# A change to a kernel

A Trainium2 kernel in raw Bass. Each change is traced through the code before it is run; then its result is given, and at the end why.

## The inputs

The reference program's inputs, by name, type and shape:

~~~text
x: float32 [3125, 64]
src: int32 [100000]
dst: int32 [100000]
edge_attr_2: float32 [100000, 2]
L0_gnn_W1: float32 [9, 64, 64]
L0_gnn_root1: float32 [64, 64]
L0_gnn_b1: float32 [64]
L0_gnn_W2: float32 [9, 64, 64]
L0_gnn_root2: float32 [64, 64]
L0_gnn_b2: float32 [64]
~~~

## The kernel

This version passes the check below.

~~~python
import concourse.bass as bass
from concourse import mybir
from contextlib import ExitStack
def spline_gnn_program(nc, x, src, dst, attr, W1, root1, b1, W2, root2, b2, out):
    fp32 = mybir.dt.float32
    i32 = mybir.dt.int32
    ALU = mybir.AluOpType
    ACT = mybir.ActivationFunctionType
    AX = mybir.AxisListType.X
    DVE_ONLY = [mybir.EngineType.DVE]
    NODES, C = x.shape
    EDGES = src.shape[0]
    K = W1.shape[0]
    KH = (K + 1) // 2
    EPS = 1e-5
    P = 125
    T = EDGES // P
    U = 8
    LOOPS = T // (2 * U)
    NB = NODES // P
    ROWS = 100
    RG = T // ROWS
    W = 8
    WG = 100
    WINDOWS = -(-NODES // WG)
    NPAD = WINDOWS * WG
    FAR = 65536.0
    CB = 4
    CHUNKS = [(c, min(CB, NB - c)) for c in range(0, NB, CB)]
    LAYERS = [(W1, root1, b1), (W2, root2, b2)]
    assert T * P == EDGES and NB * P == NODES and LOOPS * 2 * U == T and RG * ROWS == T
    ctx = ExitStack()
    with ctx:
        def sb(name, shape, dt=fp32):
            return ctx.enter_context(nc.sbuf_tensor(name, shape, dt))
        def pb(name, shape):
            return ctx.enter_context(nc.psum_tensor(name, shape, fp32))
        def sem(name):
            return ctx.enter_context(nc.semaphore(name))
        h_dram = nc.dram_tensor("h_dram", (NODES, C), fp32, kind="Internal").ap()
        base_dram = nc.dram_tensor("base_dram", (T,), i32, kind="Internal").ap()
        src_i = sb("src_i", [ROWS, RG, P], i32)
        dst_i = sb("dst_i", [ROWS, RG, P], i32)
        attr_r = sb("attr_r", [ROWS, RG, P, 2])
        src_f = sb("src_f", [ROWS, RG, P])
        dst_f = sb("dst_f", [ROWS, RG, P])
        rel_f = sb("rel_f", [ROWS, RG, P])
        near_f = sb("near_f", [ROWS, RG, P])
        mark = sb("mark", [1, 1])
        base_f = sb("base_f", [ROWS, RG])
        base_i = sb("base_i", [ROWS, RG], i32)
        far_col = sb("far_col", [ROWS, 1])
        far_one = sb("far_one", [1, 1])
        flag_i = sb("flag_i", [1, 1], i32)
        base_row = sb("base_row", [1, T], i32)
        srcT = sb("srcT", [P, T])
        relT = sb("relT", [P, T])
        farT = sb("farT", [P, T])
        vT = sb("vT", [P, 2, T])
        quad = sb("quad", [P, 2, 3, T])
        basis = sb("basis", [P, T, 2 * KH])
        ident = sb("ident", [128, 128])
        iotaN = sb("iotaN", [P, NPAD], mybir.dt.int16)
        wst = [sb(f"wst{l}", [128, KH, C]) for l in range(2)]
        bias = [sb(f"bias{l}", [128, 1]) for l in range(2)]
        x_rows = sb("x_rows", [P, NB, C])
        h_rows = sb("h_rows", [P, NB, C])
        acc = sb("acc", [128, KH, NPAD])
        outT = sb("outT", [128, 2, CB * P])
        idx = sb("idx", [P, 2, U], i32)
        xg = sb("xg", [P, 2, U, C])
        hot = sb("hot", [P, 2, U, W])
        rhs = sb("rhs", [P, 2, U, 2 * KH, W])
        gen_idx = sb("gen_idx", [P, 1], i32)
        gen_x = sb("gen_x", [P, C])
        gen_hot = sb("gen_hot", [P, WG])
        gen_rhs = sb("gen_rhs", [P, 2 * KH, WG])
        ysum = sb("ysum", [P, NB])
        ysq = sb("ysq", [P, CB, C])
        yvar = sb("yvar", [P, NB])
        ystd = sb("ystd", [P, NB])
        yrstd = sb("yrstd", [P, NB])
        eps = sb("eps", [P, 1])
        ps_t = [pb(f"ps_t{i}", [128, 512]) for i in range(2)]
        ps_e = [pb(f"ps_e{i}", [128, 512]) for i in range(2)]
        ps_d = [pb(f"ps_d{i}", [128, 512]) for i in range(2)]
        ps_g = pb("ps_g", [128, 512])
        s_src = sem("s_src")
        s_dst = sem("s_dst")
        s_attr = sem("s_attr")
        s_x = sem("s_x")
        s_w = sem("s_w")
        s_const = sem("s_const")
        s_zero = sem("s_zero")
        s_rows = sem("s_rows")
        s_dve = sem("s_dve")
        s_tr = sem("s_tr")
        s_ev = [sem(f"s_ev{i}") for i in range(2)]
        s_base_w = sem("s_base_w")
        s_base_r = sem("s_base_r")
        s_far = sem("s_far")
        s_flagT = sem("s_flagT")
        s_flag = sem("s_flag")
        s_vT = sem("s_vT")
        s_basis = sem("s_basis")
        s_idx = [sem(f"s_idx{i}") for i in range(2)]
        s_gather = [sem(f"s_gather{i}") for i in range(2)]
        s_go = sem("s_go")
        s_hot = sem("s_hot")
        s_rhs = [sem(f"s_rhs{i}") for i in range(2)]
        s_mm = [sem(f"s_mm{i}") for i in range(2)]
        s_add = sem("s_add")
        s_acc = sem("s_acc")
        s_gi = [sem(f"s_gi{i}") for i in range(2)]
        s_gx = [sem(f"s_gx{i}") for i in range(2)]
        s_gh = [sem(f"s_gh{i}") for i in range(2)]
        s_gr = [sem(f"s_gr{i}") for i in range(2)]
        s_gm = [sem(f"s_gm{i}") for i in range(2)]
        s_ga = [sem(f"s_ga{i}") for i in range(2)]
        s_dense = sem("s_dense")
        s_relu = sem("s_relu")
        s_ht = sem("s_ht")
        s_hr = sem("s_hr")
        s_hd = sem("s_hd")
        s_clear = sem("s_clear")
        s_var = sem("s_var")
        s_std = sem("s_std")
        s_fin = sem("s_fin")
        s_out = sem("s_out")
        block = ctx.enter_context(nc.Block())
        rows_view = lambda a: a.rearrange("(r g p) -> r g p", r=ROWS, p=P)
        node_view = lambda a: a.rearrange("(j p) c -> p j c", p=P)
        HALF = RG // 2
        BATCHES = [(n, h) for n in ("src", "rel", "v0", "v1", "far") for h in range(2)] + \
                  [("x", c) for c in range(len(CHUNKS))]
        NBATCH = len(BATCHES)
        BASIS_READY = [sum(kind in ("v0", "v1") or n < 4 for n, (kind, _) in enumerate(BATCHES) if n % 2 == b)
                       for b in range(2)]
        @block.sync
        def _(sp):
            sp.dma_start(src_i[:], rows_view(src)).then_inc(s_src, 16)
            sp.dma_start(dst_i[:], rows_view(dst)).then_inc(s_dst, 16)
            sp.dma_start(attr_r[:], attr.rearrange("(r g p) v -> r g p v", r=ROWS, p=P)).then_inc(s_attr, 16)
            sp.dma_start(x_rows[:], node_view(x)).then_inc(s_x, 16)
            for l, (Wl, root, b) in enumerate(LAYERS):
                sp.dma_start(wst[l][0:C], Wl[0:KH].rearrange("k c o -> c k o")).then_inc(s_w, 16)
                sp.dma_start(wst[l][C:2 * C, 0:K - KH], Wl[KH:K].rearrange("k c o -> c k o")).then_inc(s_w, 16)
                sp.dma_start(wst[l][C:2 * C, K - KH], root).then_inc(s_w, 16)
                sp.dma_start(bias[l][C:2 * C, :], b.rearrange("(c o) -> c o", o=1)).then_inc(s_w, 16)
            sp.wait_ge(s_rows, 2)
            sp.dma_start(base_dram.rearrange("(r g) -> r g", r=ROWS), base_i[:]).then_inc(s_base_w, 16)
            sp.wait_ge(s_base_w, 16)
            sp.dma_start(base_row[:], base_dram.rearrange("(o t) -> o t", o=1)).then_inc(s_base_r, 16)
            for n, (c, m) in enumerate(CHUNKS):
                sp.wait_ge(s_hr, n + 1)
                sp.dma_start(node_view(h_dram)[:, c:c + m, :], h_rows[:, c:c + m, :]).then_inc(s_hd, 16)
            sp.wait_ge(s_hd, 16 * len(CHUNKS))
            sp.wait_ge(s_fin, 1)
            sp.dma_start(node_view(out), h_rows[:]).then_inc(s_out, 16)
            sp.wait_ge(s_out, 16)
        @block.gpsimd
        def _(pool):
            nc.gpsimd.memset(ident[:], 0.0).then_inc(s_zero, 1)
            pool.wait_ge(s_zero, 1)
            nc.gpsimd.affine_select(out=ident[:], in_=ident[:], compare_op=ALU.not_equal, fill=1.0, base=0,
                                    pattern=[[-1, 128]], channel_multiplier=1).then_inc(s_const, 1)
            nc.gpsimd.iota(iotaN[:], pattern=[[1, NPAD]], base=0, channel_multiplier=0,
                           allow_small_or_imprecise_dtypes=True).then_inc(s_const, 1)
            pool.wait_ge(s_flag, 1)
            general = pool.value_load(flag_i[0:1, 0:1], min_val=0, max_val=1)
            for l in range(2):
                table = (x, h_dram)[l]
                if l == 1:
                    for n, (c, m) in enumerate(CHUNKS):
                        pool.wait_ge(s_dense, n + 1)
                        nc.gpsimd.memset(acc[0:C, :, c * P:(c + m) * P], 0.0).then_inc(s_clear, 1)
                    pool.wait_ge(s_hd, 16 * len(CHUNKS))
                with pool.Fori(0, LOOPS) as i:
                    for h in range(2):
                        pool.wait_ge(s_idx[h], i + (l * LOOPS + 1))
                        pool.sem_inc(s_go, 1)
                        for u in range(U):
                            pool.indirect_dma_start(xg[:, h, u, :], None, table,
                                                    bass.IndirectOffsetOnAxis(idx[:, h, u:u + 1], 0),
                                                    ).then_inc(s_gather[h], 16)
                with pool.If(general):
                    with pool.Fori(0, T) as t:
                        pool.wait_ge(s_gi[l], t + 1)
                        pool.sem_inc(s_go, 1)
                        pool.indirect_dma_start(gen_x[:], None, table,
                                                bass.IndirectOffsetOnAxis(gen_idx[:, 0:1], 0),
                                                ).then_inc(s_gx[l], 16)
        def evacuate(eng, copy, n):
            kind, h = BATCHES[n]
            eng.wait_ge(s_tr, n + 1)
            if kind == "x":
                c, m = CHUNKS[h]
                i = copy(acc[C:2 * C, KH - 1, c * P:(c + m) * P], ps_t[n % 2][0:C, 0:m * P])
            else:
                to = {"src": srcT[:], "rel": relT[:], "far": farT[:], "v0": vT[:, 0], "v1": vT[:, 1]}[kind]
                tiles = to.rearrange("p (r g) -> p g r", g=RG)[:, h * HALF:(h + 1) * HALF, :]
                i = copy(tiles, ps_t[n % 2][0:P, 0:HALF * ROWS].rearrange("p (g r) -> p g r", g=HALF))
            i.then_inc(s_ev[n % 2], 1)
        @block.scalar
        def _(act):
            for n in range(NBATCH):
                evacuate(act, nc.scalar.copy, n)
            act.wait_ge(s_ev[0], (NBATCH + 1) // 2)
            act.wait_ge(s_flag, 1)
            general = act.value_load(flag_i[0:1, 0:1], min_val=0, max_val=1)
            act.wait_ge(s_w, 16 * 8)
            for l in range(2):
                with act.Fori(0, LOOPS) as i:
                    for h in range(2):
                        act.wait_ge(s_mm[h], i + (l * LOOPS + 1))
                        nc.scalar.copy(idx[:, h, :], srcT[:, bass.ds(i * (2 * U) + h * U, U)]).then_inc(s_idx[h], 1)
                with act.If(general):
                    with act.Fori(0, T) as t:
                        nc.scalar.copy(gen_idx[:], srcT[:, bass.ds(t, 1)]).then_inc(s_gi[l], 1)
                        act.wait_ge(s_gm[l], t * WINDOWS + WINDOWS)
                for n, (c, m) in enumerate(CHUNKS):
                    d = l * len(CHUNKS) + n
                    act.wait_ge(s_dense, d + 1)
                    if l == 0:
                        to = acc[C:2 * C, KH - 1, c * P:(c + m) * P]
                    else:
                        if n >= 2:
                            act.wait_ge(s_ht, d - 1)
                        to = outT[C:2 * C, n % 2, 0:m * P]
                    nc.scalar.activation(to, ps_d[n % 2][C:2 * C, 0:m * P], ACT.Relu,
                                         bias=bias[l][C:2 * C, :]).then_inc(s_relu, 1)
            act.wait_ge(s_var, 1)
            nc.scalar.activation(ystd[:], yvar[:], ACT.Sqrt, bias=eps[:], scale=1.0 / C).then_inc(s_std, 1)
        def turn_back(pe, l, n):
            c, m = CHUNKS[n]
            d = l * len(CHUNKS) + n
            pe.wait_ge(s_relu, d + 1)
            if d >= 2:
                pe.wait_ge(s_hr, d - 1)
            for j in range(m):
                cols = acc[C:2 * C, KH - 1, (c + j) * P:(c + j + 1) * P] if l == 0 \
                    else outT[C:2 * C, n % 2, j * P:(j + 1) * P]
                last = nc.tensor.transpose(ps_t[d % 2][0:P, j * C:(j + 1) * C], cols, ident[C:2 * C, C:2 * C])
            last.then_inc(s_ht, 1)
        @block.tensor
        def _(pe):
            for h in range(2):
                pe.sem_inc(s_mm[h], 1)
            pe.wait_ge(s_const, 1)
            for n, (kind, h) in enumerate(BATCHES):
                if n >= 2:
                    pe.wait_ge(s_ev[n % 2], n // 2)
                if kind == "src":
                    pe.wait_ge(s_rows, 1)
                elif kind == "rel":
                    pe.wait_ge(s_rows, 3)
                elif kind == "far":
                    pe.wait_ge(s_rows, 4)
                elif kind == "x":
                    pe.wait_ge(s_x, 16)
                else:
                    pe.wait_ge(s_attr, 16)
                if kind == "x":
                    c, m = CHUNKS[h]
                    for j in range(m):
                        last = nc.tensor.transpose(ps_t[n % 2][0:C, j * P:(j + 1) * P], x_rows[:, c + j, :],
                                                   ident[0:P, 0:P])
                else:
                    for j in range(HALF):
                        g = h * HALF + j
                        rows = {"src": src_f, "rel": rel_f, "far": dst_f}[kind][:, g, :] if kind[0] != "v" \
                            else attr_r[:, g, :, int(kind[1])]
                        last = nc.tensor.transpose(ps_t[n % 2][0:P, j * ROWS:(j + 1) * ROWS], rows,
                                                   ident[0:ROWS, 0:ROWS])
                last.then_inc(s_tr, 1)
            pe.wait_ge(s_far, 1)
            nc.tensor.transpose(ps_g[0:1, 0:ROWS], far_col[:], ident[0:ROWS, 0:ROWS]).then_inc(s_flagT, 1)
            pe.wait_ge(s_flag, 1)
            general = pe.value_load(flag_i[0:1, 0:1], min_val=0, max_val=1)
            pe.wait_ge(s_w, 16 * 8)
            for l in range(2):
                with pe.Fori(0, LOOPS) as i:
                    for h in range(2):
                        pe.wait_ge(s_rhs[h], i + (l * LOOPS + 1))
                        pe.wait_ge(s_gather[h], i * (16 * U) + (l * LOOPS + 1) * 16 * U)
                        for u in range(U):
                            for half in range(2):
                                last = nc.tensor.matmul(
                                    ps_e[h][half * C:(half + 1) * C, u * KH * W:(u + 1) * KH * W],
                                    xg[:, h, u, :], rhs[:, h, u, half * KH:(half + 1) * KH, :],
                                    start=True, stop=True)
                        last.then_inc(s_mm[h], 1)
                with pe.If(general):
                    with pe.Fori(0, T) as t:
                        with pe.Fori(0, WINDOWS) as w:
                            pe.wait_ge(s_gx[l], t * 16 + 16)
                            pe.wait_ge(s_gr[l], t * WINDOWS + w + 1)
                            for half in range(2):
                                last = nc.tensor.matmul(ps_g[half * C:(half + 1) * C, 0:KH * WG], gen_x[:],
                                                        gen_rhs[:, half * KH:(half + 1) * KH, :],
                                                        start=True, stop=True)
                            last.then_inc(s_gm[l], 1)
                pe.wait_ge(s_acc, l + 1)
                for n, (c, m) in enumerate(CHUNKS):
                    d = l * len(CHUNKS) + n
                    if d >= 2:
                        pe.wait_ge(s_relu, d - 1)
                    for k in range(KH):
                        last = nc.tensor.matmul(ps_d[n % 2][C:2 * C, 0:m * P], wst[l][:, k, :],
                                                acc[:, k, c * P:(c + m) * P], start=(k == 0), stop=(k == KH - 1))
                    last.then_inc(s_dense, 1)
                    if n:
                        turn_back(pe, l, n - 1)
                turn_back(pe, l, len(CHUNKS) - 1)
        @block.vector
        def _(dve):
            chain = [0]
            def link(ins):
                chain[0] += 1
                ins.then_inc(s_dve, 1)
                dve.wait_ge(s_dve, chain[0])
            nc.vector.memset(eps[:], EPS)
            dve.sem_inc(s_add, 1)
            nc.vector.memset(basis[:, :, K:2 * KH], 0.0)
            nc.vector.memset(acc[C:2 * C, KH - 1, NODES:NPAD], 0.0)
            nc.vector.memset(acc[0:C], 0.0)
            link(nc.vector.memset(acc[C:2 * C, 0:KH - 1], 0.0))
            dve.wait_ge(s_src, 16)
            nc.vector.tensor_copy(src_f[:], src_i[:]).then_inc(s_rows, 1)
            dve.wait_ge(s_dst, 16)
            link(nc.vector.tensor_copy(dst_f[:], dst_i[:]))
            link(nc.vector.tensor_reduce(base_f[:], dst_f[:], AX, ALU.min))
            nc.vector.tensor_copy(base_i[:], base_f[:]).then_inc(s_rows, 1)
            base_b = base_f[:].rearrange("r (g o) -> r g o", o=1).broadcast_to([ROWS, RG, P])
            nc.vector.tensor_tensor(rel_f[:], dst_f[:], base_b, ALU.subtract).then_inc(s_rows, 1)
            dve.wait_ge(s_rows, 3)
            nc.vector.tensor_reduce(far_col[:], rel_f[:].rearrange("r g p -> r (g p)"), AX, ALU.max).then_inc(s_far, 1)
            link(nc.vector.tensor_scalar(near_f[:], rel_f[:], float(W), FAR, ALU.is_lt, ALU.mult))
            nc.vector.tensor_tensor(dst_f[:], dst_f[:], near_f[:], ALU.add).then_inc(s_rows, 1)
            dve.wait_ge(s_flagT, 1)
            link(nc.vector.tensor_reduce(far_one[:], ps_g[0:1, 0:ROWS], AX, ALU.max))
            nc.vector.tensor_scalar(flag_i[:], far_one[:], float(W), None, ALU.is_ge).then_inc(s_flag, 1)
            dve.wait_ge(s_ev[0], BASIS_READY[0])
            dve.wait_ge(s_ev[1], BASIS_READY[1])
            link(nc.vector.scalar_tensor_tensor(quad[:, :, 2, :], vT[:], 0.5, vT[:], ALU.mult, ALU.mult))
            link(nc.vector.tensor_tensor(quad[:, :, 0, :], quad[:, :, 2, :], vT[:], ALU.subtract))
            link(nc.vector.scalar_tensor_tensor(quad[:, :, 1, :], quad[:, :, 0, :], 0.0, quad[:, :, 2, :],
                                                ALU.add, ALU.add))
            nc.vector.tensor_scalar(quad[:, :, 1, :], quad[:, :, 1, :], -1.0, 0.5, ALU.mult, ALU.add)
            link(nc.vector.tensor_scalar(quad[:, :, 0, :], quad[:, :, 0, :], 1.0, 0.5, ALU.mult, ALU.add))
            for i in range(3):
                k3 = basis[:, :, 3 * i:3 * i + 3].rearrange("p t k -> p k t")
                first = quad[:, 0, i:i + 1, :].broadcast_to([P, 3, T])
                last = nc.vector.tensor_tensor(k3, first, quad[:, 1, :, :], ALU.mult)
            link(last)
            dve.wait_ge(s_const, 2)
            dve.wait_ge(s_ev[0], (NBATCH + 1) // 2)
            dve.wait_ge(s_ev[1], NBATCH // 2)
            dve.wait_ge(s_base_r, 16)
            general = dve.value_load(flag_i[0:1, 0:1], min_val=0, max_val=1)
            for l in range(2):
                if l == 1:
                    dve.wait_ge(s_clear, 2 * len(CHUNKS))
                with dve.Fori(0, LOOPS) as i:
                    for h in range(2):
                        n0 = l * 2 * LOOPS + h
                        dve.wait_ge(s_mm[h], i + (l * LOOPS + 1))
                        rel = relT[:, bass.ds(i * (2 * U) + h * U, U)]
                        nc.vector.tensor_tensor(
                            hot[:, h], iotaN[:, 0:W].rearrange("p (o w) -> p o w", o=1).broadcast_to([P, U, W]),
                            rel.rearrange("p (u o) -> p u o", o=1).broadcast_to([P, U, W]), ALU.is_equal,
                        ).then_inc(s_hot, 1)
                        dve.wait_ge(s_hot, i * 2 + (n0 + 1))
                        b = basis[:, bass.ds(i * (2 * U) + h * U, U), :]
                        nc.vector.tensor_tensor(
                            rhs[:, h], b.rearrange("p u (k o) -> p u k o", o=1).broadcast_to([P, U, 2 * KH, W]),
                            hot[:, h].rearrange("p u (o w) -> p u o w", o=1).broadcast_to([P, U, 2 * KH, W]),
                            ALU.mult).then_inc(s_rhs[h], 1)
                    for h in range(2):
                        t0 = l * T + h * U
                        _, at = nc.values_load_multi_w_load_instructions(
                            base_row[0:1, bass.ds(i * (2 * U) + h * U, U)], engines=DVE_ONLY, min_val=0,
                            max_val=NODES - 1, skip_runtime_bounds_check_because="a destination is a node")
                        dve.wait_ge(s_mm[h], i + (l * LOOPS + 2))
                        for u in range(U):
                            dve.wait_ge(s_add, i * (2 * U) + (t0 + u + 1))
                            window = acc[:, :, bass.ds(at[u], W)]
                            part = ps_e[h][:, u * KH * W:(u + 1) * KH * W].rearrange("c (k w) -> c k w", w=W)
                            nc.vector.tensor_tensor(window, window, part, ALU.add).then_inc(s_add, 1)
                dve.wait_ge(s_add, (l + 1) * T + 1)
                with dve.If(general):
                    with dve.Fori(0, T) as t:
                        b = basis[:, bass.ds(t, 1), :].rearrange("p o k -> p (o k)")
                        with dve.Fori(0, WINDOWS) as w:
                            nc.vector.tensor_scalar(gen_hot[:], iotaN[:, bass.ds(w * WG, WG)],
                                                    farT[:, bass.ds(t, 1)], None, ALU.is_equal).then_inc(s_gh[l], 1)
                            dve.wait_ge(s_gh[l], t * WINDOWS + w + 1)
                            nc.vector.tensor_tensor(
                                gen_rhs[:], b.rearrange("p (k o) -> p k o", o=1).broadcast_to([P, 2 * KH, WG]),
                                gen_hot[:].rearrange("p (o w) -> p o w", o=1).broadcast_to([P, 2 * KH, WG]),
                                ALU.mult).then_inc(s_gr[l], 1)
                            dve.wait_ge(s_gm[l], t * WINDOWS + w + 1)
                            window = acc[:, :, bass.ds(w * WG, WG)]
                            nc.vector.tensor_tensor(
                                window, window, ps_g[:, 0:KH * WG].rearrange("c (k w) -> c k w", w=WG), ALU.add,
                            ).then_inc(s_ga[l], 1)
                            dve.wait_ge(s_ga[l], t * WINDOWS + w + 1)
                nc.vector.memset(mark[:], 0.0).then_inc(s_acc, 1)
                for n, (c, m) in enumerate(CHUNKS):
                    d = l * len(CHUNKS) + n
                    dve.wait_ge(s_ht, d + 1)
                    rows = ps_t[d % 2][0:P, 0:m * C].rearrange("p (j c) -> p j c", c=C)
                    y = h_rows[:, c:c + m, :]
                    if l == 0:
                        nc.vector.tensor_copy(y, rows).then_inc(s_hr, 1)
                        nc.vector.memset(acc[C:2 * C, 0:KH - 1, c * P:(c + m) * P], 0.0).then_inc(s_clear, 1)
                    else:
                        if n == 0:
                            dve.wait_ge(s_hd, 16 * len(CHUNKS))
                        nc.vector.tensor_tensor(y, rows, x_rows[:, c:c + m, :], ALU.add).then_inc(s_hr, 1)
                        dve.wait_ge(s_hr, d + 1)
                        spread = lambda a: a.rearrange("p (j o) -> p j o", o=1).broadcast_to([P, m, C])
                        link(nc.vector.tensor_reduce(ysum[:, c:c + m], y, AX, ALU.add))
                        link(nc.vector.tensor_scalar(ysum[:, c:c + m], ysum[:, c:c + m], -1.0 / C, None, ALU.mult))
                        link(nc.vector.tensor_tensor(y, y, spread(ysum[:, c:c + m]), ALU.add))
                        link(nc.vector.tensor_tensor(ysq[:, 0:m, :], y, y, ALU.mult))
                        link(nc.vector.tensor_reduce(yvar[:, c:c + m], ysq[:, 0:m, :], AX, ALU.add))
            nc.vector.memset(mark[:], 0.0).then_inc(s_var, 1)
            dve.wait_ge(s_std, 1)
            link(nc.vector.reciprocal(yrstd[:], ystd[:]))
            nc.vector.tensor_tensor(h_rows[:], h_rows[:],
                                    yrstd[:].rearrange("p (j o) -> p j o", o=1).broadcast_to([P, NB, C]),
                                    ALU.mult).then_inc(s_fin, 1)
_INS = ['x', 'src', 'dst', 'edge_attr_2', 'L0_gnn_W1', 'L0_gnn_root1', 'L0_gnn_b1', 'L0_gnn_W2', 'L0_gnn_root2',
        'L0_gnn_b2']
def kernel(**inputs):
    import numpy as _np
    import concourse.bacc as _bacc
    from concourse import mybir as _mybir
    from concourse.bass_utils import run_bass_kernel_spmd as _run
    nc = _bacc.Bacc("TRN2", target_bir_lowering=False, num_devices=1)
    arrays, args = {}, []
    for name in _INS:
        a = _np.ascontiguousarray(inputs[name])
        arrays[f"in_{name}_dram"] = a
        args.append(nc.dram_tensor(f"in_{name}_dram", a.shape, _mybir.dt.from_np(a.dtype), kind="ExternalInput").ap())
    out = nc.dram_tensor("out_0_dram", (3125, 64), _mybir.dt.float32, kind="ExternalOutput").ap()
    spline_gnn_program(nc, *args, out)
    r = _run(nc, [arrays], core_ids=[0])
    return r.results[0]["out_0_dram"]
~~~

## The check

Each version is built for the chip and then run in the instruction-level simulator with its race detector on. The run must end, and the outputs must be finite and agree with the reference within bounds. A version can fail by a data race, a semaphore race, a deadlock, NaN or inf, wrong values, a read of memory that it has not written, or a refusal by the build. The simulator fills memory that was never written with NaN and refuses most reads of bytes that still belong to an earlier tile.

## Change 1, to the kernel above

~~~diff
--- before.py
+++ after.py
@@ -4,6 +4,8 @@
 def spline_gnn_program(nc, x, src, dst, attr, W1, root1, b1, W2, root2, b2, out):
     fp32 = mybir.dt.float32
     i32 = mybir.dt.int32
+    i16 = mybir.dt.int16
+    bf16 = mybir.dt.bfloat16
     ALU = mybir.AluOpType
     ACT = mybir.ActivationFunctionType
     AX = mybir.AxisListType.X
@@ -15,8 +17,13 @@
     EPS = 1e-5
     P = 125
     T = EDGES // P
-    U = 8
-    LOOPS = T // (2 * U)
+    U = 4
+    G = 4
+    D = G - 1
+    BT = U * G
+    BODIES = T // BT
+    PAIRS = BODIES // 2
+    FIFTHS = 5
     NB = NODES // P
     ROWS = 100
     RG = T // ROWS
@@ -28,7 +35,7 @@
     CB = 4
     CHUNKS = [(c, min(CB, NB - c)) for c in range(0, NB, CB)]
     LAYERS = [(W1, root1, b1), (W2, root2, b2)]
-    assert T * P == EDGES and NB * P == NODES and LOOPS * 2 * U == T and RG * ROWS == T
+    assert T * P == EDGES and NB * P == NODES and PAIRS * 2 * BT == T and NB % FIFTHS == 0 and RG * ROWS == T
     ctx = ExitStack()
     with ctx:
         def sb(name, shape, dt=fp32):
@@ -38,15 +45,20 @@
         def sem(name):
             return ctx.enter_context(nc.semaphore(name))
         h_dram = nc.dram_tensor("h_dram", (NODES, C), fp32, kind="Internal").ap()
+        src16_dram = nc.dram_tensor("src16_dram", (EDGES,), i16, kind="Internal").ap()
         base_dram = nc.dram_tensor("base_dram", (T,), i32, kind="Internal").ap()
-        src_i = sb("src_i", [ROWS, RG, P], i32)
-        dst_i = sb("dst_i", [ROWS, RG, P], i32)
-        attr_r = sb("attr_r", [ROWS, RG, P, 2])
-        src_f = sb("src_f", [ROWS, RG, P])
-        dst_f = sb("dst_f", [ROWS, RG, P])
-        rel_f = sb("rel_f", [ROWS, RG, P])
-        near_f = sb("near_f", [ROWS, RG, P])
+        stage = sb("stage", [128, 8 * RG * P])
+        row_table = lambda n, m=1: stage[0:ROWS, n * RG * P:(n + m) * RG * P]
+        by_tile = lambda a: a.rearrange("r (g p) -> r g p", p=P)
+        src_i = by_tile(row_table(0).bitcast(i32))
+        dst_i = by_tile(row_table(1).bitcast(i32))
+        src_f = by_tile(row_table(2))
+        dst_f = by_tile(row_table(3))
+        rel_f = by_tile(row_table(4))
+        near_f = by_tile(row_table(5))
+        attr_r = row_table(6, 2).rearrange("r (g p v) -> r g p v", p=P, v=2)
         mark = sb("mark", [1, 1])
+        src_16 = sb("src_16", [ROWS, RG, P], i16)
         base_f = sb("base_f", [ROWS, RG])
         base_i = sb("base_i", [ROWS, RG], i32)
         far_col = sb("far_col", [ROWS, 1])
@@ -57,20 +69,25 @@
         relT = sb("relT", [P, T])
         farT = sb("farT", [P, T])
         vT = sb("vT", [P, 2, T])
-        quad = sb("quad", [P, 2, 3, T])
+        quad = stage[0:P, 0:2 * 3 * T].rearrange("p (v n t) -> p v n t", v=2, n=3)
         basis = sb("basis", [P, T, 2 * KH])
         ident = sb("ident", [128, 128])
-        iotaN = sb("iotaN", [P, NPAD], mybir.dt.int16)
+        iotaN = sb("iotaN", [P, NPAD], i16)
         wst = [sb(f"wst{l}", [128, KH, C]) for l in range(2)]
         bias = [sb(f"bias{l}", [128, 1]) for l in range(2)]
         x_rows = sb("x_rows", [P, NB, C])
         h_rows = sb("h_rows", [P, NB, C])
         acc = sb("acc", [128, KH, NPAD])
         outT = sb("outT", [128, 2, CB * P])
-        idx = sb("idx", [P, 2, U], i32)
-        xg = sb("xg", [P, 2, U, C])
-        hot = sb("hot", [P, 2, U, W])
-        rhs = sb("rhs", [P, 2, U, 2 * KH, W])
+        idx = sb("idx", [P, 2, D, U], i32)
+        xg = sb("xg", [P, G, U, C])
+        hot = sb("hot", [P, G, U, W])
+        rhs = sb("rhs", [P, G, U, 2 * KH, W])
+        src_b = sb("src_b", [P, 2, U * P], i16)
+        node_id = sb("node_id", [P, NB])
+        pick = stage[0:P, 0:NB * U * P // 2].bitcast(bf16).rearrange("p (j e) -> p j e", e=U * P)
+        parts = sb("parts", [P, NB, 3, C], bf16)
+        rest = sb("rest", [P, CB, C])
         gen_idx = sb("gen_idx", [P, 1], i32)
         gen_x = sb("gen_x", [P, C])
         gen_hot = sb("gen_hot", [P, WG])
@@ -82,9 +99,10 @@
         yrstd = sb("yrstd", [P, NB])
         eps = sb("eps", [P, 1])
         ps_t = [pb(f"ps_t{i}", [128, 512]) for i in range(2)]
-        ps_e = [pb(f"ps_e{i}", [128, 512]) for i in range(2)]
+        ps_e = [pb(f"ps_e{i}", [128, 512]) for i in range(G)]
         ps_d = [pb(f"ps_d{i}", [128, 512]) for i in range(2)]
-        ps_g = pb("ps_g", [128, 512])
+        ps_g = ps_e[D]
+        ps_p = ps_t + ps_d
         s_src = sem("s_src")
         s_dst = sem("s_dst")
         s_attr = sem("s_attr")
@@ -104,11 +122,17 @@
         s_vT = sem("s_vT")
         s_basis = sem("s_basis")
         s_idx = [sem(f"s_idx{i}") for i in range(2)]
-        s_gather = [sem(f"s_gather{i}") for i in range(2)]
+        s_gather = [sem(f"s_gather{i}") for i in range(D)]
+        s_src16 = sem("s_src16")
+        s_src_b = [sem(f"s_src_b{i}") for i in range(2)]
+        s_pick = sem("s_pick")
+        s_used = sem("s_used")
+        s_picked = sem("s_picked")
+        s_parts = sem("s_parts")
         s_go = sem("s_go")
         s_hot = sem("s_hot")
-        s_rhs = [sem(f"s_rhs{i}") for i in range(2)]
-        s_mm = [sem(f"s_mm{i}") for i in range(2)]
+        s_rhs = [sem(f"s_rhs{i}") for i in range(G)]
+        s_mm = [sem(f"s_mm{i}") for i in range(G)]
         s_add = sem("s_add")
         s_acc = sem("s_acc")
         s_gi = [sem(f"s_gi{i}") for i in range(2)]
@@ -131,16 +155,15 @@
         rows_view = lambda a: a.rearrange("(r g p) -> r g p", r=ROWS, p=P)
         node_view = lambda a: a.rearrange("(j p) c -> p j c", p=P)
         HALF = RG // 2
-        BATCHES = [(n, h) for n in ("src", "rel", "v0", "v1", "far") for h in range(2)] + \
+        BATCHES = [(n, h) for n in ("src", "rel", "far", "v0", "v1") for h in range(2)] + \
                   [("x", c) for c in range(len(CHUNKS))]
         NBATCH = len(BATCHES)
-        BASIS_READY = [sum(kind in ("v0", "v1") or n < 4 for n, (kind, _) in enumerate(BATCHES) if n % 2 == b)
-                       for b in range(2)]
+        TABLES = 5 * 2
         @block.sync
         def _(sp):
-            sp.dma_start(src_i[:], rows_view(src)).then_inc(s_src, 16)
-            sp.dma_start(dst_i[:], rows_view(dst)).then_inc(s_dst, 16)
-            sp.dma_start(attr_r[:], attr.rearrange("(r g p) v -> r g p v", r=ROWS, p=P)).then_inc(s_attr, 16)
+            sp.dma_start(src_i, rows_view(src)).then_inc(s_src, 16)
+            sp.dma_start(dst_i, rows_view(dst)).then_inc(s_dst, 16)
+            sp.dma_start(attr_r, attr.rearrange("(r g p) v -> r g p v", r=ROWS, p=P)).then_inc(s_attr, 16)
             sp.dma_start(x_rows[:], node_view(x)).then_inc(s_x, 16)
             for l, (Wl, root, b) in enumerate(LAYERS):
                 sp.dma_start(wst[l][0:C], Wl[0:KH].rearrange("k c o -> c k o")).then_inc(s_w, 16)
@@ -151,10 +174,31 @@
             sp.dma_start(base_dram.rearrange("(r g) -> r g", r=ROWS), base_i[:]).then_inc(s_base_w, 16)
             sp.wait_ge(s_base_w, 16)
             sp.dma_start(base_row[:], base_dram.rearrange("(o t) -> o t", o=1)).then_inc(s_base_r, 16)
+            sp.wait_ge(s_rows, 5)
+            sp.dma_start(src16_dram.rearrange("(r g p) -> r g p", r=ROWS, p=P), src_16[:]).then_inc(s_src16, 16)
+            sp.wait_ge(s_src16, 16)
+            def load_sources(slot, body):
+                edges = src16_dram.rearrange("(o e) -> o e", o=1)[:, bass.ds(body * (BT * P) + D * U * P, U * P)]
+                sp.dma_start(src_b[:, slot, :], edges.broadcast_to([P, U * P])).then_inc(s_src_b[slot], 16)
+            def load_loop(l):
+                with sp.Fori(0, PAIRS - 1) as j:
+                    for b in range(2):
+                        sp.wait_ge(s_pick, j * (2 * FIFTHS) + FIFTHS * (l * BODIES + b + 1))
+                        load_sources(b, j * 2 + (b + 2))
+            for b in range(2):
+                load_sources(b, b)
+            load_loop(0)
+            for b in range(2):
+                sp.wait_ge(s_pick, FIFTHS * (BODIES + b - 1))
+                load_sources(b, b)
             for n, (c, m) in enumerate(CHUNKS):
                 sp.wait_ge(s_hr, n + 1)
                 sp.dma_start(node_view(h_dram)[:, c:c + m, :], h_rows[:, c:c + m, :]).then_inc(s_hd, 16)
             sp.wait_ge(s_hd, 16 * len(CHUNKS))
+            load_loop(1)
+            sp.wait_ge(s_pick, FIFTHS * (2 * BODIES - 1))
+            load_sources(0, 0)
+            sp.wait_ge(s_src_b[0], 16 * (BODIES + 1))
             sp.wait_ge(s_fin, 1)
             sp.dma_start(node_view(out), h_rows[:]).then_inc(s_out, 16)
             sp.wait_ge(s_out, 16)
@@ -166,6 +210,8 @@
                                     pattern=[[-1, 128]], channel_multiplier=1).then_inc(s_const, 1)
             nc.gpsimd.iota(iotaN[:], pattern=[[1, NPAD]], base=0, channel_multiplier=0,
                            allow_small_or_imprecise_dtypes=True).then_inc(s_const, 1)
+            nc.gpsimd.iota(node_id[:], pattern=[[P, NB]], base=0, channel_multiplier=1,
+                           allow_small_or_imprecise_dtypes=True).then_inc(s_const, 1)
             pool.wait_ge(s_flag, 1)
             general = pool.value_load(flag_i[0:1, 0:1], min_val=0, max_val=1)
             for l in range(2):
@@ -175,14 +221,17 @@
                         pool.wait_ge(s_dense, n + 1)
                         nc.gpsimd.memset(acc[0:C, :, c * P:(c + m) * P], 0.0).then_inc(s_clear, 1)
                     pool.wait_ge(s_hd, 16 * len(CHUNKS))
-                with pool.Fori(0, LOOPS) as i:
-                    for h in range(2):
-                        pool.wait_ge(s_idx[h], i + (l * LOOPS + 1))
-                        pool.sem_inc(s_go, 1)
-                        for u in range(U):
-                            pool.indirect_dma_start(xg[:, h, u, :], None, table,
-                                                    bass.IndirectOffsetOnAxis(idx[:, h, u:u + 1], 0),
-                                                    ).then_inc(s_gather[h], 16)
+                with pool.Fori(0, PAIRS) as j:
+                    for b in range(2):
+                        for g in range(D):
+                            if g == 0:
+                                pool.wait_ge(s_idx[b], j + (l * PAIRS + 1))
+                            pool.wait_ge(s_mm[g], j * 2 + (l * BODIES + b + 1))
+                            pool.sem_inc(s_go, 1)
+                            for u in range(U):
+                                pool.indirect_dma_start(xg[:, g, u, :], None, table,
+                                                        bass.IndirectOffsetOnAxis(idx[:, b, g, u:u + 1], 0),
+                                                        ).then_inc(s_gather[g], 16)
                 with pool.If(general):
                     with pool.Fori(0, T) as t:
                         pool.wait_ge(s_gi[l], t + 1)
@@ -209,11 +258,28 @@
             act.wait_ge(s_flag, 1)
             general = act.value_load(flag_i[0:1, 0:1], min_val=0, max_val=1)
             act.wait_ge(s_w, 16 * 8)
+            def place_indices(slot, body):
+                tiles = srcT[:, bass.ds(body * BT, D * U)].rearrange("p (g u) -> p g u", u=U)
+                nc.scalar.copy(idx[:, slot], tiles).then_inc(s_idx[slot], 1)
+            def keep_picked(body):
+                act.wait_ge(s_used, body * FIFTHS + FIFTHS)
+                act.wait_ge(s_mm[D], body + 1)
+                for u in range(U):
+                    last = nc.scalar.copy(xg[:, D, u, :], ps_p[u][0:P, 0:C])
+                last.then_inc(s_picked, 1)
+            for b in range(2):
+                place_indices(b, b)
             for l in range(2):
-                with act.Fori(0, LOOPS) as i:
-                    for h in range(2):
-                        act.wait_ge(s_mm[h], i + (l * LOOPS + 1))
-                        nc.scalar.copy(idx[:, h, :], srcT[:, bass.ds(i * (2 * U) + h * U, U)]).then_inc(s_idx[h], 1)
+                with act.Fori(0, PAIRS - 1) as j:
+                    for b in range(2):
+                        keep_picked(j * 2 + (l * BODIES + b))
+                        act.wait_ge(s_mm[D - 1], j * 2 + (l * BODIES + b + 2))
+                        place_indices(b, j * 2 + (b + 2))
+                for b in range(2):
+                    keep_picked((l + 1) * BODIES - 2 + b)
+                    if l == 0:
+                        act.wait_ge(s_mm[D - 1], BODIES + b)
+                        place_indices(b, b)
                 with act.If(general):
                     with act.Fori(0, T) as t:
                         nc.scalar.copy(gen_idx[:], srcT[:, bass.ds(t, 1)]).then_inc(s_gi[l], 1)
@@ -244,8 +310,9 @@
             last.then_inc(s_ht, 1)
         @block.tensor
         def _(pe):
-            for h in range(2):
-                pe.sem_inc(s_mm[h], 1)
+            for g in range(G):
+                pe.sem_inc(s_mm[g], 1)
+            pe.sem_inc(s_picked, 1)
             pe.wait_ge(s_const, 1)
             for n, (kind, h) in enumerate(BATCHES):
                 if n >= 2:
@@ -279,17 +346,44 @@
             general = pe.value_load(flag_i[0:1, 0:1], min_val=0, max_val=1)
             pe.wait_ge(s_w, 16 * 8)
             for l in range(2):
-                with pe.Fori(0, LOOPS) as i:
-                    for h in range(2):
-                        pe.wait_ge(s_rhs[h], i + (l * LOOPS + 1))
-                        pe.wait_ge(s_gather[h], i * (16 * U) + (l * LOOPS + 1) * 16 * U)
+                if l == 1:
+                    pe.wait_ge(s_hr, len(CHUNKS))
+                    pe.wait_ge(s_relu, len(CHUNKS))
+                pe.wait_ge(s_parts, (l + 1) * len(CHUNKS))
+                with pe.Fori(0, BODIES) as i:
+                    def pick_fifth(q):
+                        pe.wait_ge(s_pick, i * FIFTHS + (l * BODIES * FIFTHS + q + 1))
+                        if q == 0:
+                            pe.wait_ge(s_picked, i + (l * BODIES + 1))
+                        for j in range(q * NB // FIFTHS, (q + 1) * NB // FIFTHS):
+                            for u in range(U):
+                                for n in range(3):
+                                    last = nc.tensor.matmul(
+                                        ps_p[u][0:P, 0:C], pick[:, j, u * P:(u + 1) * P], parts[:, j, n, :],
+                                        start=(j == 0 and n == 0), stop=(j == NB - 1 and n == 2))
+                        last.then_inc(s_used, 1)
+                    def multiply(g):
+                        pe.wait_ge(s_rhs[g], i + (l * BODIES + 1))
+                        if g < D:
+                            pe.wait_ge(s_gather[g], i * (16 * U) + (l * BODIES + 1) * 16 * U)
+                        else:
+                            pe.wait_ge(s_picked, i + (l * BODIES + 2))
                         for u in range(U):
                             for half in range(2):
                                 last = nc.tensor.matmul(
-                                    ps_e[h][half * C:(half + 1) * C, u * KH * W:(u + 1) * KH * W],
-                                    xg[:, h, u, :], rhs[:, h, u, half * KH:(half + 1) * KH, :],
+                                    ps_e[g][half * C:(half + 1) * C, u * KH * W:(u + 1) * KH * W],
+                                    xg[:, g, u, :], rhs[:, g, u, half * KH:(half + 1) * KH, :],
                                     start=True, stop=True)
-                        last.then_inc(s_mm[h], 1)
+                        last.then_inc(s_mm[g], 1)
+                    pick_fifth(0)
+                    multiply(0)
+                    pick_fifth(1)
+                    pick_fifth(2)
+                    multiply(1)
+                    pick_fifth(3)
+                    pick_fifth(4)
+                    multiply(2)
+                    multiply(3)
                 with pe.If(general):
                     with pe.Fori(0, T) as t:
                         with pe.Fori(0, WINDOWS) as w:
@@ -326,22 +420,23 @@
             nc.vector.memset(acc[0:C], 0.0)
             link(nc.vector.memset(acc[C:2 * C, 0:KH - 1], 0.0))
             dve.wait_ge(s_src, 16)
-            nc.vector.tensor_copy(src_f[:], src_i[:]).then_inc(s_rows, 1)
+            nc.vector.tensor_copy(src_f, src_i).then_inc(s_rows, 1)
             dve.wait_ge(s_dst, 16)
-            link(nc.vector.tensor_copy(dst_f[:], dst_i[:]))
-            link(nc.vector.tensor_reduce(base_f[:], dst_f[:], AX, ALU.min))
+            link(nc.vector.tensor_copy(dst_f, dst_i))
+            link(nc.vector.tensor_reduce(base_f[:], dst_f, AX, ALU.min))
             nc.vector.tensor_copy(base_i[:], base_f[:]).then_inc(s_rows, 1)
             base_b = base_f[:].rearrange("r (g o) -> r g o", o=1).broadcast_to([ROWS, RG, P])
-            nc.vector.tensor_tensor(rel_f[:], dst_f[:], base_b, ALU.subtract).then_inc(s_rows, 1)
+            nc.vector.tensor_tensor(rel_f, dst_f, base_b, ALU.subtract).then_inc(s_rows, 1)
             dve.wait_ge(s_rows, 3)
-            nc.vector.tensor_reduce(far_col[:], rel_f[:].rearrange("r g p -> r (g p)"), AX, ALU.max).then_inc(s_far, 1)
-            link(nc.vector.tensor_scalar(near_f[:], rel_f[:], float(W), FAR, ALU.is_lt, ALU.mult))
-            nc.vector.tensor_tensor(dst_f[:], dst_f[:], near_f[:], ALU.add).then_inc(s_rows, 1)
+            nc.vector.tensor_reduce(far_col[:], rel_f.rearrange("r g p -> r (g p)"), AX, ALU.max).then_inc(s_far, 1)
+            link(nc.vector.tensor_scalar(near_f, rel_f, float(W), FAR, ALU.is_lt, ALU.mult))
+            nc.vector.tensor_tensor(dst_f, dst_f, near_f, ALU.add).then_inc(s_rows, 1)
+            nc.vector.tensor_copy(src_16[:], src_i).then_inc(s_rows, 1)
             dve.wait_ge(s_flagT, 1)
             link(nc.vector.tensor_reduce(far_one[:], ps_g[0:1, 0:ROWS], AX, ALU.max))
             nc.vector.tensor_scalar(flag_i[:], far_one[:], float(W), None, ALU.is_ge).then_inc(s_flag, 1)
-            dve.wait_ge(s_ev[0], BASIS_READY[0])
-            dve.wait_ge(s_ev[1], BASIS_READY[1])
+            for b in range(2):
+                dve.wait_ge(s_ev[b], TABLES // 2)
             link(nc.vector.scalar_tensor_tensor(quad[:, :, 2, :], vT[:], 0.5, vT[:], ALU.mult, ALU.mult))
             link(nc.vector.tensor_tensor(quad[:, :, 0, :], quad[:, :, 2, :], vT[:], ALU.subtract))
             link(nc.vector.scalar_tensor_tensor(quad[:, :, 1, :], quad[:, :, 0, :], 0.0, quad[:, :, 2, :],
@@ -358,35 +453,71 @@
             dve.wait_ge(s_ev[1], NBATCH // 2)
             dve.wait_ge(s_base_r, 16)
             general = dve.value_load(flag_i[0:1, 0:1], min_val=0, max_val=1)
+            def split(rows, c, m):
+                hi, mid, lo = (parts[:, c:c + m, n, :] for n in range(3))
+                link(nc.vector.tensor_copy(hi, rows))
+                link(nc.vector.tensor_tensor(rest[:, 0:m, :], rows, hi, ALU.subtract))
+                link(nc.vector.tensor_copy(mid, rest[:, 0:m, :]))
+                nc.vector.tensor_tensor(lo, rest[:, 0:m, :], mid, ALU.subtract).then_inc(s_parts, 1)
+                link(nc.vector.memset(mark[:], 0.0))
+            def pick_columns(slot, q):
+                for j in range(q * NB // FIFTHS, (q + 1) * NB // FIFTHS):
+                    last = nc.vector.tensor_scalar(pick[:, j, :], src_b[:, slot, :], node_id[:, j:j + 1], None,
+                                                   ALU.is_equal)
+                last.then_inc(s_pick, 1)
+            dve.wait_ge(s_x, 16)
+            for c, m in CHUNKS:
+                split(x_rows[:, c:c + m, :], c, m)
+            dve.wait_ge(s_const, 3)
+            dve.wait_ge(s_src_b[0], 16)
+            for q in range(FIFTHS):
+                pick_columns(0, q)
             for l in range(2):
                 if l == 1:
                     dve.wait_ge(s_clear, 2 * len(CHUNKS))
-                with dve.Fori(0, LOOPS) as i:
-                    for h in range(2):
-                        n0 = l * 2 * LOOPS + h
-                        dve.wait_ge(s_mm[h], i + (l * LOOPS + 1))
-                        rel = relT[:, bass.ds(i * (2 * U) + h * U, U)]
-                        nc.vector.tensor_tensor(
-                            hot[:, h], iotaN[:, 0:W].rearrange("p (o w) -> p o w", o=1).broadcast_to([P, U, W]),
-                            rel.rearrange("p (u o) -> p u o", o=1).broadcast_to([P, U, W]), ALU.is_equal,
-                        ).then_inc(s_hot, 1)
-                        dve.wait_ge(s_hot, i * 2 + (n0 + 1))
-                        b = basis[:, bass.ds(i * (2 * U) + h * U, U), :]
-                        nc.vector.tensor_tensor(
-                            rhs[:, h], b.rearrange("p u (k o) -> p u k o", o=1).broadcast_to([P, U, 2 * KH, W]),
-                            hot[:, h].rearrange("p u (o w) -> p u o w", o=1).broadcast_to([P, U, 2 * KH, W]),
-                            ALU.mult).then_inc(s_rhs[h], 1)
-                    for h in range(2):
-                        t0 = l * T + h * U
-                        _, at = nc.values_load_multi_w_load_instructions(
-                            base_row[0:1, bass.ds(i * (2 * U) + h * U, U)], engines=DVE_ONLY, min_val=0,
-                            max_val=NODES - 1, skip_runtime_bounds_check_because="a destination is a node")
-                        dve.wait_ge(s_mm[h], i + (l * LOOPS + 2))
-                        for u in range(U):
-                            dve.wait_ge(s_add, i * (2 * U) + (t0 + u + 1))
-                            window = acc[:, :, bass.ds(at[u], W)]
-                            part = ps_e[h][:, u * KH * W:(u + 1) * KH * W].rearrange("c (k w) -> c k w", w=W)
-                            nc.vector.tensor_tensor(window, window, part, ALU.add).then_inc(s_add, 1)
+                with dve.Fori(0, PAIRS) as j:
+                    for b in range(2):
+                        body = l * BODIES + b
+                        first = lambda g: j * (2 * BT) + (b * BT + g * U)
+                        for g in range(G):
+                            dve.wait_ge(s_mm[g], j * 2 + (body + 1))
+                            rel = relT[:, bass.ds(first(g), U)]
+                            nc.vector.tensor_tensor(
+                                hot[:, g], iotaN[:, 0:W].rearrange("p (o w) -> p o w", o=1).broadcast_to([P, U, W]),
+                                rel.rearrange("p (u o) -> p u o", o=1).broadcast_to([P, U, W]), ALU.is_equal,
+                            ).then_inc(s_hot, 1)
+                            dve.wait_ge(s_hot, j * (2 * G) + (body * G + g + 1))
+                            bs = basis[:, bass.ds(first(g), U), :]
+                            nc.vector.tensor_tensor(
+                                rhs[:, g],
+                                bs.rearrange("p u (k o) -> p u k o", o=1).broadcast_to([P, U, 2 * KH, W]),
+                                hot[:, g].rearrange("p u (o w) -> p u o w", o=1).broadcast_to([P, U, 2 * KH, W]),
+                                ALU.mult).then_inc(s_rhs[g], 1)
+                        def add_group(g):
+                            _, at = nc.values_load_multi_w_load_instructions(
+                                base_row[0:1, bass.ds(first(g), U)], engines=DVE_ONLY, min_val=0,
+                                max_val=NODES - 1, skip_runtime_bounds_check_because="a destination is a node")
+                            dve.wait_ge(s_mm[g], j * 2 + (body + 2))
+                            for u in range(U):
+                                dve.wait_ge(s_add, j * (2 * BT) + (body * BT + g * U + u + 1))
+                                window = acc[:, :, bass.ds(at[u], W)]
+                                part = ps_e[g][:, u * KH * W:(u + 1) * KH * W]
+                                nc.vector.tensor_tensor(window, window, part.rearrange("c (k w) -> c k w", w=W),
+                                                        ALU.add).then_inc(s_add, 1)
+                        def pick_next(q):
+                            dve.wait_ge(s_used, j * (2 * FIFTHS) + (body * FIFTHS + q + 1))
+                            if q == 0:
+                                dve.wait_ge(s_src_b[1 - b], j * 16 + 16 * (l * PAIRS + b + 1))
+                            pick_columns(1 - b, q)
+                        pick_next(0)
+                        add_group(0)
+                        pick_next(1)
+                        pick_next(2)
+                        add_group(1)
+                        pick_next(3)
+                        pick_next(4)
+                        add_group(2)
+                        add_group(3)
                 dve.wait_ge(s_add, (l + 1) * T + 1)
                 with dve.If(general):
                     with dve.Fori(0, T) as t:
@@ -413,6 +544,8 @@
                     y = h_rows[:, c:c + m, :]
                     if l == 0:
                         nc.vector.tensor_copy(y, rows).then_inc(s_hr, 1)
+                        dve.wait_ge(s_hr, d + 1)
+                        split(y, c, m)
                         nc.vector.memset(acc[C:2 * C, 0:KH - 1, c * P:(c + m) * P], 0.0).then_inc(s_clear, 1)
                     else:
                         if n == 0:
~~~

### Trace

**Step 1. The hunks in order.**
- Constants: `U = 4`, `G = 4`, `D = 3`, `BT = 16`, `FIFTHS = 5`. HALF*ROWS must fit one bank and T must divide by 32 and 100, which gives T = 800, RG = 8, BODIES = 50, PAIRS = 25. NB = 25, seven CHUNKS, and three basis triples give K = 9, KH = 5.
- Buffers: `stage` holds the row tables, then `quad`, then `pick`. New are `src_16`, `src_b`, `node_id`, `parts`, `rest`, `src16_dram`. `xg`, `hot`, `rhs` get G slots.
- PSUM: four `ps_e`, `ps_g = ps_e[D]`, `ps_p = ps_t + ps_d`.
- Semaphores: `s_src16`, `s_src_b`, `s_pick`, `s_used`, `s_picked`, `s_parts`; wider `s_gather`, `s_rhs`, `s_mm`.
- BATCHES: `far` moves before `v0`.
- SP: store of `src_16`, `load_sources`, `load_loop`. Pool: third iota, regrouped gathers. ACT: `place_indices`, `keep_picked`. PE: `pick_fifth`, `multiply`. DVE: `split`, `pick_columns`, regrouped adds.

**Step 2. Space.** `stage` is 8·8·125·4 = 32000 bytes, the sum of the seven tables it replaces. Removing `quad` frees 19200. Added are about 2000 + 2000 + 100 + 9600 + 1024 + 32, under 14.8 KB, so SBUF use falls. PSUM is 2 + 4 + 2 = 8 banks, exactly the eight that exist.

**Step 3. Does `quad` overwrite a live row table?** `quad` covers bytes 0 to 19200: tables 0 to 4. DVE first waits `s_ev[b] >= TABLES // 2`, that is 5 each. Batches 0,2,4,6,8 and 1,3,5,7,9 are exactly the table batches in the new order, so every PE transpose of `src_f`, `rel_f`, `dst_f`, `attr_r` has completed. The added read `tensor_copy(src_16[:], src_i)` precedes on DVE, with linked operations between it and `quad`. The SP store reads `src_16`, which is separate. That reorder of BATCHES is what makes the count right.

**Step 4. Does `pick` overwrite live data?** It covers 25·500·2 = 25000 bytes, all of `quad`, the last 800 bytes of `rel_f`, `near_f` and the first 1000 bytes of `attr_r`. The last `quad` reader is closed by `link(last)`; `attr_r` is covered by step 3. The bitcast doubles 6250 words to 12500 elements, 25 × 500.

**Step 5. Can `far` third deadlock?** PE waits `s_rows` 4, which comes from `dst_f` plus `near_f`. DVE reaches it before `s_flagT` and needs only DMAs. Then `s_rows` 5 releases SP. No cycle.

**Step 6. Source loads.** Body k's picks end at `s_pick` = 5(k+1). `load_loop(0)` waits 10j + 5(b+1): at j=0, b=0 that is 5, body 0 done, and body 2 goes into slot 0. At j=23, b=1 it waits 240, body 47, and loads 49. The reloads wait 245 and 250, bodies 48 and 49. The last load waits 495, body 98. Slot 0 gets 1+24+1+24+1 = 51 loads; DVE's last wait (l=1, j=24, b=1) is 24·16 + 16·27 = 16·51. For b=0, j=0 it is slot 1 at 16. Two loads on one semaphore never overlap, since each follows a pick that waited for the former. The Trainium skill's DMA page warns of sharing a semaphore between DMAs in flight; this does not do so. The edge offset body·2000 + 1500 is tile 12 of the body, as needed.

**Step 7. Is SP blocked in the layer change?** DVE in body 49 needs load 26 of slot 0, released at 245, which body 47 produced. SP then stores `h_dram`, and only afterwards enters `load_loop(1)`; bodies 0 and 1 are already loaded. Nothing earlier depends on the later loop.

**Step 8. Indices and gathers.** `s_idx[b]` gets 1 up front, 24 in the loop, 1 at the end of layer 0: layer 1 starts at a wait for 26, which is met. Reuse waits `s_mm[2] >= n + 2`, so group 2 of body n is multiplied; PE waited all three `s_gather` before that, so `idx[:, b]` has been read. Pool waits `s_mm[g] >= n + 1` before writing `xg[:, g]`, and PE consumed the former 64 counts. Closed by those two waits.

**Step 9. The picked group.** PE's `sem_inc(s_picked, 1)` makes 1. Body n waits n+1 at `q == 0`, finishes at `s_used` = 5n+5, ACT also waits `s_mm[3] >= n + 1`, copies four banks, and `multiply(3)` waits n+2. For n=0: 1, 5, 1, 2; for n=49: 50, 250, 50, 51. ACT next waits for `multiply(2)`, which PE issues without needing ACT. The two incrementers of `s_picked` are ordered, since ACT's first needs `s_used`.

**Step 10. Does DVE refill `pick` or reuse `ps_e` early?** `pick_next(q)` waits `s_used >= 5n + q + 1`, the matmuls of that fifth. PE waits `s_pick >= 5n + q + 1`, produced one body earlier. `ps_e[g]` of the next body needs `s_rhs[g]`, issued by DVE after all adds. `s_hot` and `s_add` count 4 and 16 per body; the final `s_add` is 801, then 1601.

**Step 11. Banks shared with other phases.** Before the first pick, could an `x` evacuation still read `ps_t`? PE waits `s_parts` 7; `split` follows DVE's waits for all 17 evacuations. Before the dense phase, `multiply(3)` of body 49 waited for ACT's copies. Before layer 1, PE waits `s_hr` 7 and `s_relu` 7, so DVE and ACT have left `ps_t` and `ps_d`. `ps_g` in `ps_e[3]`: the flag transpose is read before `s_flag`, on which PE waits; the general branch is gated by `s_gr` and DVE order.

**Step 12. Accumulation and values.** Each `ps_p[u]` is its own bank, with start only at j=0, n=0. By the Trainium skill's PSUM page `first_mm` clears the written bank and quadrants; interleaved multiplies go to other banks. 75 matmuls sum pick × (hi, mid, lo). Three bf16 pieces rebuild fp32 closely, and `node_id` = 125j + p matches `node_view`. Operands: int16 and an fp32 column in, bf16 SBUF out; matmul bf16 × bf16 into fp32, all legal.

**Step 13. `parts` rewritten for layer 1.** Would PE still read it? DVE's last `pick_next(4)` of layer 0 waits `s_used` 250, all 50 bodies. `split(y, c, m)` follows a wait on `s_hr`. `rest` is reused behind a linked memset.

**Step 14. Weighing.** No count or handover found disagrees. The riskiest new access is `pick` matmuls into `ps_t` and `ps_d`, closed by the `s_parts`, `s_hr`, `s_relu` and `s_picked` waits. What remains is a builder refusal of the bitcast views or of the run-time broadcast DMA, for which nothing printed speaks. The forecast is a pass.

Verdict before the run: it passes the check (chance of passing: 80 in 100).

### Result

The version passed the check.

## Why change 1 passed

A near version failed with a data race:

~~~text
PsumBankConflict: PSUM bank conflict (core 0): PE WRITE(ps_e0) and the earlier DVE READ(ps_e0) both use PSUM bank 2, partitions 0-31, and nothing orders them: the earlier instruction is DVE instruction #101 and engine PE is only synchronized with DVE instructions through #90.
Prior Instruction I-2078 : DVE TensorTensor out=[dt.float32@acc_set:R[DVE_tmp_2081][[16000, 128], [3200, 5], [1, 8]]] in=[dt.float32@acc_set:R[DVE_tmp_2081][[16000, 128], [3200, 5], [1, 8]], dt.float32@ps_e0_set+120:[[512, 128], [1, 40]]] op=AluOpType.add  update:S[s_add]++1
[cut]
~~~

From that version to this one:

~~~diff
--- before.py
+++ after.py
@@ -100,9 +100,8 @@
         eps = sb("eps", [P, 1])
         ps_t = [pb(f"ps_t{i}", [128, 512]) for i in range(2)]
-        ps_e = [pb(f"ps_e{i}", [128, 512]) for i in range(2)]
+        ps_e = [pb(f"ps_e{i}", [128, 512]) for i in range(G)]
         ps_d = [pb(f"ps_d{i}", [128, 512]) for i in range(2)]
-        ps_g = pb("ps_g", [128, 512])
+        ps_g = ps_e[D]
         ps_p = ps_t + ps_d
-        group_ps = [ps_e[g % 2][:, (g // 2) * U * KH * W:(g // 2 + 1) * U * KH * W] for g in range(G)]
         s_src = sem("s_src")
         s_dst = sem("s_dst")
@@ -373,5 +372,5 @@
                             for half in range(2):
                                 last = nc.tensor.matmul(
-                                    group_ps[g][half * C:(half + 1) * C, u * KH * W:(u + 1) * KH * W],
+                                    ps_e[g][half * C:(half + 1) * C, u * KH * W:(u + 1) * KH * W],
                                     xg[:, g, u, :], rhs[:, g, u, half * KH:(half + 1) * KH, :],
                                     start=True, stop=True)
@@ -503,5 +502,5 @@
                                 dve.wait_ge(s_add, j * (2 * BT) + (body * BT + g * U + u + 1))
                                 window = acc[:, :, bass.ds(at[u], W)]
-                                part = group_ps[g][:, u * KH * W:(u + 1) * KH * W]
+                                part = ps_e[g][:, u * KH * W:(u + 1) * KH * W]
                                 nc.vector.tensor_tensor(window, window, part.rearrange("c (k w) -> c k w", w=W),
                                                         ALU.add).then_inc(s_add, 1)
~~~

It holds because every group has its own PSUM bank: `ps_e = [pb(f"ps_e{i}", [128, 512]) for i in range(G)]`. The place nearest to breaking is `multiply(g)` on PE while DVE still adds an earlier group. Within a body PE waits only on `s_pick`, which DVE raised one body earlier, on `s_rhs[g]`, and on `s_gather[g]` or `s_picked`; none of these waits for `add_group(0)` of that body. With four banks none is needed: `ps_e[g]` is rewritten only in the next body, after `pe.wait_ge(s_rhs[g], ...)`, whose increment DVE issues after all the former body's adds; the Trainium skill's PSUM page gives VectorE a strict FIFO queue.

The near version used `ps_e[g % 2]`, so groups 0 and 2 shared ps_e0. The message names a DVE add reading ps_e0 at offset 120, the `u` = 3 tile of group 0 (3·40), and a PE write to the same bank, PE being synchronized only through #90 while the read is #101. The writer is likely `multiply(2)`; the message does not name it. Columns differed, but the bank is what counts: the message says so, and the PSUM page makes bank and quadrant the unit of collision. Of the two further banks, one comes from folding `ps_g` into `ps_e[D]`; the other is the eighth bank, which the near version's seven PSUM tensors left unused.

The trace in hindsight. The forecast was right. Step 10 decided it: `ps_e[g]` is rewritten only behind `s_rhs[g]`, and step 2 counted the eight banks that make one bank per group possible. Neither step said that a bank shared by two groups would lack an order within a body, which is what the near version's run shows. Recounted: 51 loads and 816 on slot 0, 26 on `s_idx`, 51 on `s_picked`, 801 and 1601 on `s_add`, 17 evacuations, 14756 added bytes against 19200 freed. Two remarks were false, without touching the verdict. Step 3 says that the reorder of BATCHES makes the count right, but in the old order too the ten table batches come first, five of each parity, so `TABLES // 2` covers them either way. Step 1 calls the iota of `node_id` the third; it is the second iota and the third increment of `s_const`. The result settles step 14's doubt about a builder refusal of the bitcast views and the broadcast load; what a chip does was not run.

To carry over. When a pipeline gets more groups in flight, check that two groups whose matmuls and evacuations overlap never share a PSUM bank and quadrant, even at disjoint columns, unless semaphores order the PE write and the DVE read.
